# A change to a kernel

A Trainium2 kernel in raw Bass. Each change is traced through the code before it is run; then its result is given, and at the end why.

## The inputs

From the reference program:

~~~python
kernel_name = 'mk_seq_preln_d1_jaxref_r8_cdaf72'
_drawn_inputs = setup_inputs
def setup_inputs(seed: int=0):
    np.random.seed(seed)
    _w = jnp.asarray
    def _L0_attn_setup():
        import jax, jax.numpy as jnp
        import numpy as np
        E = 128
        H = 16
        HD = E // H
        MAX_REL = 20
        key = jax.random.key(seed)
        ks = jax.random.split(key, 12)
        B, S = (4, 128)
        def lin_w(k):
            return jax.random.normal(k, (E, E), dtype=jnp.float32) * (1.0 / np.sqrt(E))
        return {'hidden_states': jax.random.normal(ks[0], (B, S, E), dtype=jnp.float32), 'Wq': lin_w(ks[1]), 'bq': jnp.zeros((E,), jnp.float32), 'Wk': lin_w(ks[2]), 'bk': jnp.zeros((E,), jnp.float32), 'Wv': lin_w(ks[3]), 'bv': jnp.zeros((E,), jnp.float32), 'Wo': lin_w(ks[4]), 'bo': jnp.zeros((E,), jnp.float32), 'rel_k': jax.random.uniform(ks[5], (2 * MAX_REL + 1, HD), jnp.float32, -0.24, 0.24), 'rel_v': jax.random.uniform(ks[6], (2 * MAX_REL + 1, HD), jnp.float32, -0.24, 0.24)}
    _L0_attn_in = _L0_attn_setup()
    def _L0_ffn_setup():
        import jax, jax.numpy as jnp
        import numpy as np
        DIM = 128
        HIDDEN = 384
        SCALE = 1.0 / 127.0
        def _dequant(w_int, dtype):
            return w_int.astype(dtype) * jnp.asarray(SCALE, dtype)
        key = jax.random.key(seed)
        k_x, k_g, k_u, k_d = jax.random.split(key, 4)
        x = jax.random.normal(k_x, (4, 256, DIM), dtype=jnp.float32)
        w_gate = jax.random.randint(k_g, (HIDDEN, DIM), -127, 128, dtype=jnp.int32)
        w_up = jax.random.randint(k_u, (HIDDEN, DIM), -127, 128, dtype=jnp.int32)
        w_down = jax.random.randint(k_d, (DIM, HIDDEN), -127, 128, dtype=jnp.int32)
        return {'x': x, 'w_gate': w_gate, 'w_up': w_up, 'w_down': w_down}
    _L0_ffn_in = _L0_ffn_setup()
    _d = {'L0_attn_hidden_states': _L0_attn_in['hidden_states'], 'L0_attn_Wq': _L0_attn_in['Wq'], 'L0_attn_bq': _L0_attn_in['bq'], 'L0_attn_Wk': _L0_attn_in['Wk'], 'L0_attn_bk': _L0_attn_in['bk'], 'L0_attn_Wv': _L0_attn_in['Wv'], 'L0_attn_bv': _L0_attn_in['bv'], 'L0_attn_Wo': _L0_attn_in['Wo'], 'L0_attn_bo': _L0_attn_in['bo'], 'L0_attn_rel_k': _L0_attn_in['rel_k'], 'L0_attn_rel_v': _L0_attn_in['rel_v'], 'L0_ffn_w_gate': _L0_ffn_in['w_gate'], 'L0_ffn_w_up': _L0_ffn_in['w_up'], 'L0_ffn_w_down': _L0_ffn_in['w_down']}
    _x0 = _d['L0_attn_hidden_states']
    _d['L0_attn_hidden_states'] = jax.random.normal(jax.random.fold_in(jax.random.key(seed), 1), (16, 512, 128), dtype=_x0.dtype)
    del _x0
    return _d
def setup_inputs(seed=0):
    import zlib
    import numpy as np
    out = dict(_drawn_inputs(seed))
    spreads = {'L0_attn_bq': (0.0, 0.53),
     'L0_attn_bk': (0.0, 0.8),
     'L0_attn_bv': (0.0, 0.1),
     'L0_attn_bo': (0.0, 0.1)}
    factors = {'L0_attn_rel_k': 2.784}
    for name, (base, spread) in spreads.items():
        noise = np.random.default_rng([zlib.crc32(name.encode()), seed]).standard_normal(out[name].shape)
        drawn = base * np.exp(spread * noise) if base else spread * noise
        out[name] = jnp.asarray(drawn.astype(out[name].dtype))
    for name, factor in factors.items():
        out[name] = (out[name] * factor).astype(out[name].dtype)
    return out
~~~

## The kernel

This version passes the check below. Parts that the changes do not touch are left out, as marked.

~~~python
from contextlib import ExitStack
import numpy as np
import concourse.bass as bass
from concourse import mybir
F32 = mybir.dt.float32
BF16 = mybir.dt.bfloat16
I32 = mybir.dt.int32
ALU = mybir.AluOpType
ACT = mybir.ActivationFunctionType
AX_X, AX_XY = mybir.AxisListType.X, mybir.AxisListType.XY
ONES_BF16 = float(np.array([0x3F803F80], np.uint32).view(np.float32)[0])
P = 128
B, S, E = 16, 512, 128
H, HD = 16, 8
REL = 20
NREL = 2 * REL + 1
T = S // P
U = B * T
F = 384
FC = F // P
EPS = 1e-5
SLOTS = 6
K_SLOT = {0: (0, 3, 5), 1: (1, 4), 2: (2,)}
# ... lines 24 to 39 stand in the diff
NQ4 = 4
ZLO_0 = P + REL - QB
ZLO_W = ZLO_0 + P
ZHI_0 = -QB
ZHI_W = ZHI_0 + REL + P
EXT_0 = 176
EXT = 2 * EXT_0 + 1
VW = 2 * T * H * V16
VGW = VW + 4 * T * H
def bc(ap, axis, n):
    ap = ap.unsqueeze(axis)
    shape = list(ap.shape)
    shape[axis] = n
    return ap.to_broadcast(shape)
class At:
    def __init__(self, it, c, per, total):
        self.it, self.c, self.per, self.total = it, c, per, total
        self.fixed = isinstance(it, int)
    def plus(self, n):
        return At(self.it, self.c + n, self.per, self.total)
    def count(self, each=1, extra=0):
        return self.it * (self.per * each) + (self.c * each + extra)
    def even(self, n):
        return self.it * (self.per // (2 * n)) + self.c // (2 * n)
    def exists(self):
        return not self.fixed or 0 <= self.it * self.per + self.c < self.total
    def since(self, n):
        return not self.fixed or self.it * self.per + self.c >= n
# ... lines 68 to 75 left out
class Memory:
    def __init__(self, nc, ctx):
        self.nc, self.ctx = nc, ctx
    def sb(self, name, shape, dt=F32):
        return self.ctx.enter_context(self.nc.sbuf_tensor(name, shape, dt))
    def ps(self, name, shape, dt=F32):
        return self.ctx.enter_context(self.nc.psum_tensor(name, shape, dt))
    def sem(self, name):
        return self.ctx.enter_context(self.nc.semaphore(name))
def setup_constants(nc, m, k, d):
    s_ld, s_id, s_z, s_vg, s_v = (m.sem("su_" + n) for n in ("loaded", "pool", "zero", "values", "vector"))
    ones = m.sb("su_ones", [P, P])
# ... lines 88 to 98 left out
    def toeplitz_k(dst, width, origin):
        for j in range(QB):
            src = bass.AP(d["rkx"].tensor, EXT_0 - origin - j, [[0, SLOTS], [EXT, HD], [1, width]])
            loads.append((dst[QROW * j:QROW * j + OPR, :], src))
    def toeplitz_v(dst, nq, first):
        src = bass.AP(d["rvx"].tensor, (EXT_0 + first) * HD, [[HD, P], [1, nq * HD]])
# ... lines 105 to 119 left out
    with nc.Block() as block:
        @block.sync
        def _(sp):
            sp.wait_ge(s_z, 1)
            for dst, src in loads:
                sp.dma_start(dst, src).then_inc(s_ld, 16)
        @block.gpsimd
        def _(pool):
            n = 0
            def link(ins):
                nonlocal n
                n += 1
                ins.then_inc(s_id, 1)
                pool.wait_ge(s_id, n)
# ... lines 134 to 137 left out
            for b in range(WR):
                w = k["wmask"][b * WB * HD:(b + 1) * WB * HD, :]
                link(nc.gpsimd.affine_select(out=w, in_=ones[b * WB * HD:(b + 1) * WB * HD, 0:WB], compare_op=ALU.is_ge, fill=0.0,
                                             base=-HD * (WB - 1), pattern=[[HD, WB]], channel_multiplier=1))
                link(nc.gpsimd.affine_select(out=w, in_=w, compare_op=ALU.is_ge, fill=0.0,
# ... lines 143 to 157 stand in the diff
        @block.vector
        def _(dve):
            n = 0
            def link(ins):
                nonlocal n
                n += 1
                ins.then_inc(s_v, 1)
                dve.wait_ge(s_v, n)
# ... lines 166 to 173 stand in the diff
            link(nc.vector.tensor_scalar(z[:, ZLO_W:], z[:, ZLO_W:], rkj[:, 1:2], None, ALU.subtract))
            for part in range(PARTS):
                link(nc.vector.tensor_copy(zp[:, :], z[:, :]))
# ... lines 177 to 188 left out
                link(nc.vector.tensor_tensor(k["bv2"][:, side, :].rearrange("p (h d) -> p h d", d=HD),
                                             bvb[:, :].rearrange("p (h d) -> p h d", d=HD),
                                             bc(rvb[:, side, :], 1, H), ALU.add))
# ... lines 192 to 209 left out
        ins = nc.vector.bn_stats(tmp["st"][:, t, :], x[:, t, :])
# ... lines 211 to 213 left out
        ins = nc.vector.bn_aggr(tmp["mv"][:, t, :], tmp["st"][:, t, :])
    ins.then_inc(s_var, 1)
def inverse_deviation(nc, pool, k, tmp, at, s_var, s_eps, s_rstd):
    pool.wait_ge(s_var, at.count(1, 1))
    nc.gpsimd.tensor_tensor(tmp["std"][:, :], tmp["mv"][:, :, 1], k["eps"][:, 0:1].to_broadcast([P, T]), ALU.add).then_inc(s_eps, 1)
    pool.wait_ge(s_eps, at.count(1, 1))
    nc.gpsimd.tensor_tensor(tmp["rstd"][:, :], tmp["std"][:, :], k["root"][:, 0:1].to_broadcast([P, T]), ALU.pow).then_inc(s_rstd, 1)
def layernorm_rows(nc, x, xn, tmp):
    for t in range(T):
        ins = nc.vector.tensor_scalar(xn[:, t, :], x[:, t, :], tmp["mv"][:, t, 0:1], tmp["rstd"][:, t:t + 1],
                                      ALU.subtract, ALU.mult)
    return ins
# ... lines 226 to 237 stand in the diff
    xnT = m.sb("a_xnT", [P, S])
    QF = [m.sb(f"a_qf{p}", [P, S]) for p in range(2)]
    PB = [m.sb(f"a_parts{p}", [P, 2, PARTS, S], BF16) for p in range(2)]
    VT = k["vg"]
    VR = [m.sb(f"a_vr{p}", [P, S]) for p in range(2)]
# ... lines 243 to 249 left out
    PR = [m.ps(f"a_pr{p}", [P, 2, S]) for p in range(2)]
# ... lines 251 to 256 left out
    def at0(c):
        return At(0, c, 2, B)
    with nc.Block() as block:
        @block.sync
        def _(sp):
            def load_x(at):
                sp.dma_start(X[at.c % 2][:, :, :],
                             d["x"][bass.ds(at.count(), 1)].rearrange("o (t p) e -> p (o t) e", p=P)).then_inc(x_in[at.c % 2], 16)
            load_x(at0(0))
            load_x(at0(1))
            def step(at):
# ... lines 268 to 274 left out
                v, guard = (d[n][bass.ds(at.count(), 1)].rearrange("o p t -> p (o t)") for n in ("v", "guard"))
# ... lines 276 to 353 left out
        def _(act):
            def rows(at):
# ... lines 356 to 359 left out
            def part(at, n, part, bank):
# ... lines 361 to 403 left out
        def _(dve):
            def linker(at, done):
                def link(ins):
                    nonlocal done
                    done += 1
                    ins.then_inc(s["dv"], 1)
                    dve.wait_ge(s["dv"], at.count(NLINK, done))
# ... lines 411 to 413 left out
                def link(ins):
                    ins.then_inc(s["stats"], 1)
                    dve.wait_ge(s["stats"], at.count(1, 1))
# ... lines 417 to 426 left out
            def step(at):
# ... lines 428 to 435 left out
                nc.vector.tensor_tensor(dr[:, :], pd[:, :], db[:, 0, :], ALU.subtract).then_inc(s["dsplit"], 1)
# ... lines 437 to 451 left out
            run(dve, step, 2, B)
def stage_attend(nc, m, k, d):
# ... lines 454 to 483 stand in the diff
        return abs(t - i) <= 1
    def blocks(t, i, g):
# ... lines 486 to 497 stand in the diff
            def load_v(at):
                p = (at.c // T) % 2
                batch = bass.ds(at.it * 2 + at.c // T, 1)
                sp.dma_start(VR[p][:, :], d["v"][batch].rearrange("o p c -> (o p) c")).then_inc(v_in[p], 16)
                sp.dma_start(VG[p][:, VW:], d["guard"][batch].rearrange("o p c -> (o p) c")).then_inc(v_in[p], 16)
            def guard_rows(at):
                sp.wait_ge(s["mt_copied"], at.count(1, 1))
# ... lines 505 to 512 stand in the diff
            guard_rows(at0(0))
            def unit(at):
# ... lines 515 to 521 stand in the diff
                    sp.dma_start(d["xo"][bass.ds(at.count(1, -2), 1)].rearrange("o p c -> (o p) c"), XN[at.c % 2][:, :])\
                        .then_inc(xo_out[at.c % 2], 16)
                if at.plus(1).exists():
                    guard_rows(at.plus(1))
# ... lines 526 to 528 left out
                sp.dma_start(d["xo"][u], XN[u % 2][:, :]).then_inc(xo_out[u % 2], 16)
            for p in range(2):
# ... lines 531 to 598 stand in the diff
                v = VG[p][:, 0:VW].rearrange("p (s t h c) -> p s t h c", s=2, t=T, h=H)
                if t == 0 and at.since(1):
# ... lines 601 to 634 stand in the diff
                pe.wait_ge(s["mp_ready"], at.count(1, 1))
                nc.tensor.transpose(MIB, NP[:, :, :].rearrange("p c h -> p (c h)"), idb[:, :]).then_inc(s["mt_ready"], 1)
            def output_transposes(at):
                pe.wait_ge(s["xt_ready"], at.count(1, 1))
                for g in range(NQ4):
                    ins = nc.tensor.transpose(MI[:, g * P:(g + 1) * P], XT[:, g * P:(g + 1) * P], k["ident"][:, :])
# ... lines 641 to 658 stand in the diff
                        if c == 1:
# ... lines 660 to 695 stand in the diff
        def _(act):
            def exponentials(at, c):
# ... lines 698 to 714 stand in the diff
                    act.wait_ge(s["m_out"], at.count(16))
                nc.scalar.copy(MT[:, :], MI[0:6 * H, 0:P // 2].bitcast(BF16)).then_inc(s["mt_copied"], 1)
            def output_copy(at):
                act.wait_ge(s["pv_ready"], at.count(1, 1))
                if at.since(1):
                    act.wait_ge(s["xtt_ready"], at.count(1))
                nc.scalar.copy(XT[:, :], PV[:, :]).then_inc(s["xt_ready"], 1)
            guard_copy(at0(0))
# ... lines 723 to 731 stand in the diff
        @block.vector
# ... lines 733 to 766 stand in the diff
                dve.wait_ge(s["xtt_ready"], at.count(1, 1))
                v = MI[:, :].rearrange("p (n c) -> p n c", c=32)
                nc.vector.reciprocal(RD[:, :], v[:, :, HD]).then_inc(s["rd"], 1)
                dve.wait_ge(s["rd"], at.count(1, 1))
                if at.since(2):
                    dve.wait_ge(xo_out[at.c % 2], at.even(1) * 16)
# ... lines 773 to 798 stand in the diff
    XNT = [m.sb(f"c_xnT{p}", [P, S]) for p in range(2)]
    xn, fin, aT = m.sb("c_xn", [P, T, E]), m.sb("c_fin", [P, T, E]), m.sb("c_aT", [P, S])
    sg, hh = m.sb("c_sg", [P, FC, S]), m.sb("c_hh", [P, FC, S])
    tmp = {"st": m.sb("c_st", [P, T, 6]), "mv": m.sb("c_mv", [P, T, 2]), "std": m.sb("c_std", [P, T]),
           "rstd": m.sb("c_rstd", [P, T]), "gap": m.sb("c_gap", [P, 1])}
    pA, pT, py, po = (m.ps(f"c_p{n}", [P, S]) for n in ("a", "t", "y", "o"))
# ... lines 805 to 809 left out
    def at0(c):
        return At(0, c, 2, B)
    with nc.Block() as block:
        @block.sync
        def _(sp):
            def load(at):
                p = at.c % 2
                sp.dma_start(XA[p][:, :, :], d["xo"][bass.ds(at.count(T), T)].rearrange("t p e -> p t e")).then_inc(x_in[p], 16)
                sp.dma_start(X[p][:, :, :], d["x"][bass.ds(at.count(), 1)].rearrange("o (t p) e -> p (o t) e", p=P)).then_inc(x_in[p], 16)
            load(at0(0))
            load(at0(1))
            def step(at):
# ... lines 822 to 825 left out
                sp.dma_start(d["out"][bass.ds(at.count(), 1)].rearrange("o (t p) e -> p (o t) e", p=P), fin[:, :, :]).then_inc(s["out"], 16)
# ... lines 827 to 829 left out
        def _(pool):
            def biased(at):
                x = X[at.c % 2]
                pool.wait_ge(x_in[at.c % 2], at.even(1) * 32 + 32)
                nc.gpsimd.tensor_tensor(x[:, :, :], x[:, :, :], bc(k["bo"][:, :], 1, T), ALU.add).then_inc(s["xb"], 1)
# ... lines 835 to 928 left out
        def _(dve):
# ... lines 930 to 937 left out
                def link(ins):
                    ins.then_inc(s["dv"], 1)
                    dve.wait_ge(s["dv"], at.count(1, 1))
# ... lines 941 to 946 left out
            def hidden(at, c):
# ... lines 948 to 951 left out
                nc.vector.tensor_tensor(hh[:, c, :], sg[:, c, :], PU[(at.c * FC + c) % 2][:, :], ALU.mult).then_inc(s["hid"], 1)
            residual(at0(0))
            normalise(at0(0))
            def step(at):
# ... lines 956 to 966 left out
                nc.vector.tensor_tensor(fin[:, :, :], po[:, :].rearrange("p (t e) -> p t e", t=T), X1[at.c % 2][:, :, :],
                                        ALU.add).then_inc(s["fin"], 1)
            run(dve, step, 2, B)
def program(nc, d):
# ... lines 971 to 974 left out
    with ExitStack() as keep:
        m = Memory(nc, keep)
        k = {"ident": m.sb("ident", [P, P]), "wmask": m.sb("wmask", [P, WB]),
             "red": m.sb("red", [P, WR, V16]), "z": m.sb("z", [P, ZLO_W + ZHI_W], BF16),
             "tvd": m.sb("tvd", [P, P * HD]), "tvm": m.sb("tvm", [P, CW * HD]), "tvp": m.sb("tvp", [P, CW * HD]),
             "wq": m.sb("wq", [P, P]), "wk": m.sb("wk", [P, P]), "wv": m.sb("wv", [P, P]), "wo": m.sb("wo", [P, P]),
             "bq": m.sb("bq", [P, 1]), "bk0": m.sb("bk0", [P, 1]), "relend": m.sb("relend", [P, H]),
             "bv2": m.sb("bv2", [P, 2, P]), "bo": m.sb("bo", [P, P]), "relbd": m.sb("relbd", [P, 2, H * REL], BF16),
             "wg": m.sb("wg", [P, F]), "wu": m.sb("wu", [P, F]), "wd": m.sb("wd", [P, FC, P]),
# ... lines 984 to 991 stand in the diff
            with ExitStack() as ctx:
                stage(nc, Memory(nc, ctx), k, d)
def kernel(**inputs):
# ... lines 995 to 1001 left out
    arrays = {
# ... lines 1003 to 1007 left out
        "rkj": np.tile(rel_k[[0, NREL - 1]].T, (SLOTS, 1)),
# ... lines 1009 to 1019 left out
~~~

## The check

Each version is built for the chip and then run in the instruction-level simulator with its race detector on. The run must end, and the outputs must be finite and agree with the reference within bounds. A version can fail by a data race, a semaphore race, a deadlock, NaN or inf, wrong values, a read of memory that it has not written, or a refusal by the build. The simulator fills memory that was never written with NaN and refuses most reads of bytes that still belong to an earlier tile.

## Change 1, to the kernel above

~~~diff
--- before.py
+++ after.py
@@ -24,16 +24,20 @@
 Q_SLOT = {0: (0, 1, 2), 1: (3, 4), 2: (5,)}
 PARTS = 3
 OPR = SLOTS * HD
-GROW = 96
+HALF = 64
+HP = P // HALF
+HH = H // HP
+GROW = OPR
 DROW = GROW + 3
 ROWS = DROW + 3
 HG = 8
 NG = H // HG
 SUB = T * NG
+NBANK = 3
 QB = 2
 QROW = 64
 QROWS = QROW * (QB - 1) + OPR
-WB = 8
+WB = 4
 WR = P // (WB * HD)
 CW = -(-REL // WB) * WB
 V16 = 16
@@ -143,15 +147,10 @@
                                              base=HD * WB - 1, pattern=[[-HD, WB]], channel_multiplier=-1))
             link(nc.gpsimd.memset(k["red"][:, :, :], 0.0))
             for p in range(2):
-                nc.gpsimd.memset(k["q"][p][:, :, :].rearrange("p h t -> p (h t)").bitcast(F32), 0.0)
                 nc.gpsimd.memset(k["qd"][p][:, :, :].rearrange("p h t -> p (h t)").bitcast(F32), 0.0)
                 nc.gpsimd.memset(k["vg"][p][:, 0:VW], 0.0).then_inc(s_vg, 1)
         @block.scalar
         def _(act):
-            act.wait_ge(s_id, 1)
-            for lo, hi, value in ((0, GROW, 0.0), (GROW, P, 1.0)):
-                nc.scalar.activation(k["k"][1][lo:hi, :, :].rearrange("p h t -> p (h t)"),
-                                     ones[lo:hi, 0:1].to_broadcast([hi - lo, H * S]), ACT.Copy, scale=value)
             act.wait_ge(s_ld, 16 * len(loads))
             for dst, src in ((k["wg"][:, :], wgi[:, :]), (k["wu"][:, :], wui[:, :]), (k["wd"][:, :, :], wdi[:, :, :])):
                 nc.scalar.activation(dst, src, ACT.Copy, scale=float(np.float32(1.0 / 127.0)))
@@ -166,8 +165,9 @@
             for tile in (z, rkj, slot):
                 ins = nc.vector.memset(tile[:, :], 0.0)
             ins.then_inc(s_z, 1)
-            nc.vector.memset(k["k"][0][0:GROW, :, :], 0.0)
-            nc.vector.memset(k["k"][0][GROW:P, :, :].rearrange("p h t -> p (h t)").bitcast(F32), ONES_BF16)
+            for p in range(2):
+                nc.vector.memset(k["k"][p][:, :, :].rearrange("p h t -> p (h t)").bitcast(F32), ONES_BF16)
+                nc.vector.memset(k["q"][p][:, :, :].rearrange("p h t -> p (h t)").bitcast(F32), 0.0)
             dve.wait_ge(s_ld, 16 * len(loads))
             dve.wait_ge(s_id, 3 + 2 * WR + 1)
             link(nc.vector.tensor_scalar(z[:, 0:ZLO_W], z[:, 0:ZLO_W], rkj[:, 0:1], None, ALU.subtract))
@@ -226,12 +226,15 @@
 def load_score_operands(sp, k, d, batch, p):
     for name, dst, slots_of in (("kop", k["k"][p], K_SLOT), ("qop", k["q"][p], Q_SLOT)):
         for part, slots in slots_of.items():
-            src = d[name][bass.ds(batch, 1), part].rearrange("o (d h) t -> (o d) h t", h=H)
-            if name == "qop":
-                sp.dma_start(dst[slots[0] * HD:(slots[-1] + 1) * HD, :, :], bc(src, 0, len(slots))).then_inc(k["kq_in"][p], 16)
-            else:
-                for n in slots:
-                    sp.dma_start(dst[n * HD:(n + 1) * HD, :, :], src).then_inc(k["kq_in"][p], 16)
+            src = d[name][bass.ds(batch, 1), part].rearrange("o (d hh hp) t -> hp (o d) hh t", hp=HP, hh=HH)
+            for hp in range(HP):
+                row = HALF * hp
+                if name == "qop":
+                    sp.dma_start(dst[row + slots[0] * HD:row + (slots[-1] + 1) * HD, :, :],
+                                 bc(src[hp], 0, len(slots))).then_inc(k["kq_in"][p], 16)
+                else:
+                    for n in slots:
+                        sp.dma_start(dst[row + n * HD:row + (n + 1) * HD, :, :], src[hp]).then_inc(k["kq_in"][p], 16)
 def stage_project(nc, m, k, d):
     X = [m.sb(f"a_x{p}", [P, T, E]) for p in range(2)]
     xn = m.sb("a_xn", [P, T, E])
@@ -454,30 +457,33 @@
     K, Q, VG = k["k"], k["q"], k["vg"]
     QD = k["qd"]
     PR = [m.sb(f"b_p{p}", [P, T, H, P]) for p in range(2)]
-    WM = m.sb("b_wm", [P, 2, P // (2 * WR * WB), H, WB])
+    WM = m.sb("b_wm", [P, P // (WR * WB), H, WB])
     VR = [m.sb(f"b_vr{p}", [P, S]) for p in range(2)]
     XT = m.sb("b_xt", [P, NQ4 * P])
     XN = [m.sb(f"b_xn{p}", [P, E]) for p in range(2)]
     RD = m.sb("b_rd", [P, H])
     MX = [m.sb(f"b_mx{p}", [P, H]) for p in range(2)]
-    nm, r1, r2 = (m.sb(f"b_{n}", [P, H]) for n in ("nm", "r1", "r2"))
+    nm, r1 = (m.sb(f"b_{n}", [P, H]) for n in ("nm", "r1"))
     NP = m.sb("b_np", [P, 6, H], BF16)
     MT = m.sb("b_mt", [6 * H, P], BF16)
     idb = m.sb("b_idb", [P, P], BF16)
-    SC = [m.ps(f"b_s{p}", [P, 2, S]) for p in range(2)]
-    PA = [m.ps(f"b_a{p}", [P, S]) for p in range(2)]
+    SC = [m.ps(f"b_s{n}", [P, S]) for n in range(NBANK)]
+    PA = [m.ps(f"b_a{n}", [P, S]) for n in range(NBANK)]
     PV = m.ps("b_pv", [P, NQ4 * P])
     MI = m.ps("b_mi", [P, S])
     names = ("init", "a_ready", "a_used", "s_ready", "p_ready", "w_ready", "w_masked", "pv_ready", "xt_ready", "rd",
              "mp_ready", "mt_ready", "mt_copied", "xtt_ready", "norm", "m_out", "m_in", "xo_out0", "xo_out1",
-             "qd_ready", "v_ready", "dv", "v_in0", "v_in1")
+             "qd_ready", "v_ready", "guard", "v_in0", "v_in1")
     s = {n: m.sem("b_s_" + n) for n in names}
     v_in, xo_out = ([s[f"{n}{p}"] for p in range(2)] for n in ("v_in", "xo_out"))
     kq_in = k["kq_in"]
-    NKQ = PARTS + SLOTS
-    MCH = 6
+    NKQ = HP * (PARTS + SLOTS)
+    NGD = 3
+    NQD = HP * QB
     SCALE = float(1.0 / np.sqrt(np.float32(HD)))
     PER = 2 * T
+    LEAD = 2
+    UB = 2 * SUB
     def at0(c):
         return At(0, c, PER, U)
     def window(t, i):
@@ -486,12 +492,11 @@
         half = P // QB // 2
         near = {0: range(half * g, half * (g + 1)), -1: range(REL // QB), 1: range((P - REL) // QB, P // QB)}
         return near.get(t - i, range(0))
-    def row_heads(i, c):
-        other = (32, 48, 56, 40, 56, 24, 24, 40)
-        scores = [(2 if n // NG == i else 1) * H + len(blocks(n // NG, i, n % NG)) for n in range(SUB)]
-        work = np.cumsum([0] + [a + b for a, b in zip(scores, other)])
-        first, last = (int(round(H * w / work[-1])) for w in work[c:c + 2])
-        return range(first, last)
+    def bank_of(at, n):
+        return (at.c * UB + n) % NBANK
+    def freed(at, n):
+        n += at.c * UB
+        return at.it * (PER * UB) + (n - NBANK + 1 if n >= NBANK else 0)
     with nc.Block() as block:
         @block.sync
         def _(sp):
@@ -505,8 +510,9 @@
                 sp.dma_start(d["gt"][at.c % 2], MT[:, :]).then_inc(s["m_out"], 16)
                 sp.wait_ge(s["m_out"], at.count(16, 16))
                 p, i = (at.c // T) % 2, at.c % T
-                sp.dma_start(Q[p][GROW:ROWS, :, i * P:(i + 1) * P], d["gt"][at.c % 2].rearrange("(c h) q -> c h q", h=H))\
-                    .then_inc(s["m_in"], 16)
+                src = d["gt"][at.c % 2].rearrange("(c hh hp) q -> hp c hh q", hp=HP, hh=HH)
+                for hp in range(HP):
+                    sp.dma_start(Q[p][HALF * hp + GROW:HALF * hp + ROWS, :, i * P:(i + 1) * P], src[hp]).then_inc(s["m_in"], 16)
             load_v(at0(0))
             load_score_operands(sp, k, d, 1, 1)
             load_v(at0(T))
@@ -515,7 +521,7 @@
                 if at.c % T == 0 and at.since(T) and at.plus(T).exists():
                     sp.wait_ge(s["s_ready"], at.count(SUB))
                     load_score_operands(sp, k, d, at.it * 2 + at.c // T + 1, (at.c // T + 1) % 2)
-                    sp.wait_ge(s["w_ready"], at.count(2))
+                    sp.wait_ge(s["w_ready"], at.count(1))
                     load_v(at.plus(T))
                 if at.since(2):
                     sp.wait_ge(s["norm"], at.count(1, -1))
@@ -531,68 +537,121 @@
                 sp.wait_ge(xo_out[p], 16 * U // 2)
         @block.gpsimd
         def _(pool):
-            def unit(at):
+            def guard_parts(at):
                 p, i = (at.c // T) % 2, at.c % T
-                one = bc(k["one"][0:OPR, 0:1].to_broadcast([OPR, H]), 2, P // QB)
+                def link(n, ins):
+                    ins.then_inc(s["guard"], 1)
+                    pool.wait_ge(s["guard"], at.count(NGD, n))
+                pool.wait_ge(s["a_used"], at.count(H, H))
+                if i == 0:
+                    pool.wait_ge(v_in[p], (at.even(T) + 1) * 32)
+                if at.since(1):
+                    pool.wait_ge(s["mt_ready"], at.count(1))
+                nc.gpsimd.tensor_tensor(NP[:, 3:6, :], VG[p][:, VW + T * H:VGW].rearrange("p (c t h) -> p c t h", c=3, t=T)[:, :, i, :],
+                                        bc(k["one"][:, 0:1].to_broadcast([P, H]), 1, 3), ALU.mult)
+                link(1, nc.gpsimd.tensor_tensor(nm[:, :], MX[at.c % 2][:, :], VG[p][:, VW + i * H:VW + (i + 1) * H], ALU.subtract))
+                link(2, nc.gpsimd.tensor_tensor(NP[:, 0, :], nm[:, :], k["one"][:, 0:1].to_broadcast([P, H]), ALU.mult))
+                nc.gpsimd.tensor_tensor(r1[:, :], nm[:, :], NP[:, 0, :], ALU.subtract)
+                link(3, nc.gpsimd.tensor_tensor(NP[:, 1, :], nm[:, :], NP[:, 0, :], ALU.subtract))
+                nc.gpsimd.tensor_tensor(NP[:, 2, :], r1[:, :], NP[:, 1, :], ALU.subtract).then_inc(s["mp_ready"], 1)
+            def query_blocks(at):
+                p, i = (at.c // T) % 2, at.c % T
                 if i == 0:
                     pool.wait_ge(kq_in[p], (at.even(T) + 1) * (16 * NKQ))
                 if at.since(2):
                     pool.wait_ge(s["s_ready"], at.count(SUB, -SUB))
                 if i == 1:
                     pool.wait_ge(s["v_ready"], at.it * 2 + (at.c // T + 1))
-                for j in range(QB):
-                    src = Q[p][0:OPR, :, i * P + j:(i + 1) * P:QB]
-                    ins = nc.gpsimd.tensor_tensor(QD[at.c % 2][QROW * j:QROW * j + OPR, :, j:P:QB], src, one, ALU.mult)
-                ins.then_inc(s["qd_ready"], 1)
-                if i == 0:
-                    pool.wait_ge(s["qd_ready"], at.count(1, 1))
-                    pool.wait_ge(v_in[p], (at.even(T) + 1) * 32)
-                    for side in range(2):
-                        v = VG[p][:, side * VW // 2:(side + 1) * VW // 2].rearrange("p (t h c) -> p t h c", t=T, h=H)
-                        ins = nc.gpsimd.tensor_tensor(v[:, :, :, 0:HD], VR[p][:, :].rearrange("p (t h d) -> p t h d", t=T, h=H),
-                                                      bc(k["bv2"][:, side, :].rearrange("p (h d) -> p h d", h=H), 1, T), ALU.add)
-                    ins.then_inc(s["v_ready"], 1)
+                pool.wait_ge(s["mp_ready"], at.count(1, 1))
+                for hp in range(HP):
+                    one = bc(k["one"][HALF * hp:HALF * hp + OPR, 0:1].to_broadcast([OPR, HH]), 2, P // QB)
+                    for j in range(QB):
+                        src = Q[p][HALF * hp:HALF * hp + OPR, :, i * P + j:(i + 1) * P:QB]
+                        dst = QD[at.c % 2][QROW * j:QROW * j + OPR, :, :].rearrange("p (hh hp) t -> p hp hh t", hp=HP)[:, hp, :, j:P:QB]
+                        nc.gpsimd.tensor_tensor(dst, src, one, ALU.mult).then_inc(s["qd_ready"], 1)
+                        pool.wait_ge(s["qd_ready"], at.count(NQD, hp * QB + j + 1))
+            def values(at):
+                p = (at.c // T) % 2
+                pool.wait_ge(v_in[p], (at.even(T) + 1) * 32)
+                for side in range(2):
+                    v = VG[p][:, side * VW // 2:(side + 1) * VW // 2].rearrange("p (t h c) -> p t h c", t=T, h=H)
+                    ins = nc.gpsimd.tensor_tensor(v[:, :, :, 0:HD], VR[p][:, :].rearrange("p (t h d) -> p t h d", t=T, h=H),
+                                                  bc(k["bv2"][:, side, :].rearrange("p (h d) -> p h d", h=H), 1, T), ALU.add)
+                ins.then_inc(s["v_ready"], 1)
+            guard_parts(at0(0))
+            def unit(at):
+                query_blocks(at)
+                if at.c % T == 0:
+                    values(at)
+                if at.plus(1).exists():
+                    guard_parts(at.plus(1))
             run(pool, unit, PER, U)
         @block.tensor
         def _(pe):
-            def row_scores(at, heads):
+            def row_pair(at, hh, bank):
                 p, i = (at.c // T) % 2, at.c % T
-                if at.c % T == 0 and heads[0] == 0:
-                    pe.wait_ge(kq_in[p], (at.even(T) + 1) * (16 * NKQ))
-                for h in heads:
-                    if at.since(1) or h >= 2:
-                        pe.wait_ge(s["a_used"], at.count(H, h - 1))
-                    nc.tensor.matmul(PA[h % 2][:, :], Q[p][0:GROW, h, i * P:(i + 1) * P], K[p][0:GROW, h, :],
+                for hp in range(HP):
+                    r = slice(HALF * hp, HALF * hp + OPR)
+                    nc.tensor.matmul(PA[(bank + hp) % NBANK][:, :], Q[p][r, hh, i * P:(i + 1) * P], K[p][r, hh, :],
                                      start=True, stop=True).then_inc(s["a_ready"], 1)
+            def row_pair_ahead(at, hh):
+                v = at.plus(LEAD)
+                if v.c % T == 0 and hh == 0:
+                    pe.wait_ge(kq_in[(v.c // T) % 2], (v.even(T) + 1) * (16 * NKQ))
+                pe.wait_ge(s["a_used"], freed(at, 2 * hh + 1) + LEAD * H)
+                row_pair(v, hh, bank_of(at, 2 * hh))
+            def head_scores(at, c, hp, n, opens):
+                t, g, i, p = c // NG, c % NG, at.c % T, (at.c // T) % 2
+                rows = DROW if t <= i else ROWS
+                r = slice(HALF * hp, HALF * hp + rows)
+                out = SC[bank_of(at, 2 * c + n)]
+                if t == i:
+                    hhs, w, q0, col = range(HH), 32, 64 * g + 32 * n, lambda hh: (2 * hh + hp) * 32
+                elif window(t, i):
+                    hhs, w, q0, col = range(HH // NG * g, HH // NG * (g + 1)), 64, 64 * n, lambda hh: (2 * hh + hp - HG * g) * 64
+                else:
+                    hhs, w, q0, col = range(HH // NG * g, HH // NG * (g + 1)), P, 0, lambda hh: (hh - HH // NG * g) * P
+                return [(out[:, col(hh):col(hh) + w], K[p][r, hh, t * P:(t + 1) * P],
+                         Q[p][r, hh, i * P + q0:i * P + q0 + w], opens and hh == hhs[0]) for hh in hhs]
+            def both_halves(at, c, banks, opens):
+                halves = [head_scores(at, c, hp, banks[hp], opens) for hp in range(HP)]
+                for pair in zip(*halves):
+                    for o, lhs, rhs, first in pair:
+                        ins = nc.tensor.matmul(o, lhs, rhs, start=first, stop=True, skip_group_check=True)
+                return ins
+            def relative_scores(at, c):
+                t, g, i = c // NG, c % NG, at.c % T
+                if c == NG * max(i - 1, 0):
+                    pe.wait_ge(s["qd_ready"], at.count(NQD, NQD))
+                heads, nq = (range(H), 32) if t == i else (range(HG * g, HG * g + HG), 64)
+                for b in blocks(t, i, g):
+                    x0 = (ZLO_0 if t <= i else ZLO_W + ZHI_0) + (t - i) * P - QB * b
+                    out = SC[bank_of(at, 2 * c + QB * b // nq % 2)]
+                    o = out[:, :].rearrange("p (h q) -> p h q", q=nq)[:, :, QB * b % nq:QB * b % nq + QB]
+                    ins = nc.tensor.matmul(o, k["z"][0:QROWS, x0:x0 + P],
+                                           QD[at.c % 2][0:QROWS, heads[0]:heads[-1] + 1, b * QB:(b + 1) * QB],
+                                           start=False, stop=True, skip_group_check=True)
+                return ins
             def scores(at, c):
-                t, g, i, p = c // NG, c % NG, at.c % T, (at.c // T) % 2
-                out = SC[c % 2]
-                if at.since(1) or c >= 2:
-                    pe.wait_ge(s["p_ready"], at.count(SUB, c - 1))
+                t, i = c // NG, at.c % T
+                ahead = at.plus(LEAD).exists()
+                if at.since(1) or c >= 1:
+                    pe.wait_ge(s["p_ready"], freed(at, 2 * c + 1))
                 if c == 0:
-                    pe.wait_ge(s["m_in"], at.count(16, 16))
-                rows = DROW if t <= i else ROWS
-                for h in range(H) if t == i else range(HG * g, HG * g + HG):
-                    lhs, hh = K[p][0:rows, h, t * P:(t + 1) * P], h % HG
-                    if t == i:
-                        pieces = [(n, h * 32, 32, 64 * g + 32 * n) for n in range(2)]
-                    elif window(t, i):
-                        pieces = [(n, hh * 64, 64, 64 * n) for n in range(2)]
-                    else:
-                        pieces = [(hh // 4, hh % 4 * P, P, 0)]
-                    for n, col, width, q0 in pieces:
-                        ins = nc.tensor.matmul(out[:, n, col:col + width], lhs, Q[p][0:rows, h, i * P + q0:i * P + q0 + width],
-                                               start=col == 0, stop=True, skip_group_check=True)
-                if window(t, i):
-                    if c == NG * max(i - 1, 0):
-                        pe.wait_ge(s["qd_ready"], at.count(1, 1))
-                    heads, nq = (range(H), 32) if t == i else (range(HG * g, HG * g + HG), 64)
-                    for b in blocks(t, i, g):
-                        x0 = (ZLO_0 if t <= i else ZLO_W + ZHI_0) + (t - i) * P - QB * b
-                        o = out[:, QB * b // nq % 2, :].rearrange("p (h q) -> p h q", q=nq)[:, :, QB * b % nq:QB * b % nq + QB]
-                        ins = nc.tensor.matmul(o, k["z"][0:QROWS, x0:x0 + P],
-                                               QD[at.c % 2][0:QROWS, heads[0]:heads[-1] + 1, b * QB:(b + 1) * QB],
-                                               start=False, stop=True, skip_group_check=True)
+                    pe.wait_ge(s["m_in"], at.count(32, 32))
+                if not window(t, i):
+                    if ahead:
+                        row_pair_ahead(at, c)
+                    ins = both_halves(at, c, (0, 1), True)
+                elif ahead:
+                    both_halves(at, c, (0, 1), True)
+                    row_pair_ahead(at, c)
+                    both_halves(at, c, (1, 0), False)
+                    ins = relative_scores(at, c)
+                else:
+                    both_halves(at, c, (0, 1), True)
+                    relative_scores(at, c)
+                    ins = both_halves(at, c, (1, 0), False)
                 ins.then_inc(s["s_ready"], 1)
             def value_products(at, t):
                 i, p = at.c % T, (at.c // T) % 2
@@ -601,34 +660,32 @@
                     pe.wait_ge(s["xt_ready"], at.count(1))
                 if t == 0 and i == 0:
                     pe.wait_ge(s["v_ready"], at.it * 2 + (at.c // T + 1))
-                pe.wait_ge(s["p_ready"], at.count(SUB, NG * (t + 1)))
+                pe.wait_ge(s["p_ready"], at.count(UB, 2 * NG * (t + 1)))
                 for g in range(H // NQ4):
                     for a in range(NQ4):
                         h = NQ4 * a + g
                         nc.tensor.matmul(PV[32 * a:32 * a + V16, g * P:(g + 1) * P], v[:, 0 if t <= i else 1, t, h, :],
                                          PR[at.c % 2][:, t, h, :], start=(t == 0 and g == 0), stop=True,
                                          skip_group_check=True)
-            def relative_values(at, half):
+            def relative_values(at):
                 i = at.c % T
-                for n in range(P // (2 * WB)):
-                    qb = half * P // (2 * WB) + n
-                    jobs = [(i, k["tvd"], P - WB - WB * qb)]
-                    if i > 0 and qb < CW // WB:
-                        jobs.append((i - 1, k["tvm"], CW - WB - WB * qb))
-                    if i < T - 1 and qb >= (P - CW) // WB:
-                        jobs.append((i + 1, k["tvp"], P - WB - WB * qb))
-                    r0, grp = (n % WR) * WB * HD, n // WR
-                    for j, (t, tab, q0) in enumerate(jobs):
-                        ins = nc.tensor.matmul(MI[r0:r0 + WB * HD, grp * H * WB:(grp + 1) * H * WB],
-                                               tab[:, q0 * HD:(q0 + WB) * HD], PR[at.c % 2][:, t, :, qb * WB:(qb + 1) * WB],
-                                               start=j == 0, stop=j == len(jobs) - 1)
+                jobs = [(qb, i, k["tvd"], P - WB - WB * qb) for qb in range(P // WB)]
+                if i > 0:
+                    jobs += [(qb, i - 1, k["tvm"], CW - WB - WB * qb) for qb in range(CW // WB)]
+                if i < T - 1:
+                    jobs += [(qb, i + 1, k["tvp"], P - WB - WB * qb) for qb in range((P - CW) // WB, P // WB)]
+                for n, (qb, t, tab, q0) in enumerate(jobs):
+                    r0, grp = qb % WR * WB * HD, qb // WR
+                    ins = nc.tensor.matmul(MI[r0:r0 + WB * HD, grp * H * WB:(grp + 1) * H * WB],
+                                           tab[:, q0 * HD:(q0 + WB) * HD], PR[at.c % 2][:, t, :, qb * WB:(qb + 1) * WB],
+                                           start=n < WR, stop=True, skip_group_check=True)
                 ins.then_inc(s["w_ready"], 1)
             def relative_value_sums(at):
-                pe.wait_ge(s["w_masked"], at.count(2, 2))
+                pe.wait_ge(s["w_masked"], at.count(1, 1))
                 for b in range(WR):
                     for a in range(NQ4):
                         o = PV[32 * a:32 * a + V16, :].rearrange("p (h g b q) -> p h g b q", h=NQ4, b=WR, q=WB)[:, :, :, b, :]
-                        w = WM[:, :, :, NQ4 * a:NQ4 * a + NQ4, :].rearrange("p c g h q -> p h (c g) q")
+                        w = WM[:, :, NQ4 * a:NQ4 * a + NQ4, :].rearrange("p g h q -> p h g q")
                         ins = nc.tensor.matmul(o, k["red"][:, b, :], w, start=False, stop=True, skip_group_check=True)
                 ins.then_inc(s["pv_ready"], 1)
             def guard_transpose(at):
@@ -641,18 +698,19 @@
                 ins.then_inc(s["xtt_ready"], 1)
             MIB = MI[0:6 * H, 0:P // 2].bitcast(BF16)
             pe.wait_ge(s["init"], 1)
-            row_scores(at0(0), range(H))
-            guard_transpose(at0(0))
-            row_scores(at0(1), range(H))
+            pe.wait_ge(kq_in[0], 16 * NKQ)
+            for u in range(LEAD):
+                for hh in range(HH):
+                    n = H * u + 2 * hh
+                    if n >= 2:
+                        pe.wait_ge(s["a_used"], n - 1)
+                    row_pair(at0(u), hh, n)
+                if u == 0:
+                    guard_transpose(at0(0))
             def unit(at):
                 before = at.plus(-1)
                 for c in range(SUB):
-                    heads = row_heads(at.c % T, c) if at.plus(2).exists() else ()
-                    if heads:
-                        row_scores(at.plus(2), heads[:1])
                     scores(at, c)
-                    if heads[1:]:
-                        row_scores(at.plus(2), heads[1:2])
                     if before.exists():
                         if c == 0:
                             value_products(before, T - 1)
@@ -660,36 +718,29 @@
                             if at.since(2):
                                 pe.wait_ge(s["norm"], at.count(1, -1))
                             else:
-                                pe.wait_ge(s["mt_copied"], 2)
-                            relative_values(before, 0)
+                                pe.wait_ge(s["mt_copied"], 1)
+                            relative_values(before)
                         if c == 2:
-                            pe.wait_ge(s["w_masked"], before.count(2, 1))
-                            relative_values(before, 1)
-                        if c == 3:
                             relative_value_sums(before)
-                    if c == 3 and at.plus(1).exists():
+                    if c == 2 and at.plus(1).exists():
                         if not at.since(1):
                             pe.wait_ge(s["mt_copied"], 1)
                         guard_transpose(at.plus(1))
+                    if c == 3 and before.exists():
+                        if at.plus(1).exists():
+                            pe.wait_ge(s["mt_copied"], at.count(1, 2))
+                        output_transposes(before)
                     if c == 4:
-                        if before.exists():
-                            if at.plus(1).exists():
-                                pe.wait_ge(s["mt_copied"], at.count(1, 2))
-                            output_transposes(before)
                         value_products(at, 0)
                     if c == 5:
                         value_products(at, 1)
                     if c == 7:
                         value_products(at, 2)
-                    if heads[2:]:
-                        row_scores(at.plus(2), heads[2:])
             run(pe, unit, PER, U)
             end = at0(U - 1)
             value_products(end, T - 1)
             pe.wait_ge(s["norm"], U - 1)
-            relative_values(end, 0)
-            pe.wait_ge(s["w_masked"], 2 * U - 1)
-            relative_values(end, 1)
+            relative_values(end)
             relative_value_sums(end)
             output_transposes(end)
         @block.scalar
@@ -698,17 +749,20 @@
                 t, g, i = c // NG, c % NG, at.c % T
                 act.wait_ge(s["s_ready"], at.count(SUB, c + 1))
                 if c == 0 and at.since(2):
-                    act.wait_ge(s["w_ready"], at.count(2, -2))
-                out = PR[at.c % 2][:, t, HG * g:HG * g + HG, :]
-                if t == i:
-                    src = SC[c % 2][:, :, :].rearrange("p c (h q) -> p c h q", h=H)
-                    out = PR[at.c % 2][:, t, :, 64 * g:64 * g + 64].rearrange("p h (c q) -> p c h q", c=2)
-                elif window(t, i):
-                    src = SC[c % 2][:, :, :].rearrange("p c (h q) -> p c h q", h=HG)
-                    out = out.rearrange("p h (c q) -> p c h q", c=2)
-                else:
-                    src = SC[c % 2][:, :, :].rearrange("p c (h q) -> p (c h) q", q=P)
-                nc.scalar.activation(out, src, ACT.Exp, scale=SCALE).then_inc(s["p_ready"], 1)
+                    act.wait_ge(s["w_ready"], at.count(1, -1))
+                for n in range(2):
+                    src = SC[bank_of(at, 2 * c + n)][:, :]
+                    if t == i:
+                        src = src.rearrange("p (h q) -> p h q", h=H)
+                        q0 = 64 * g + 32 * n
+                        out = PR[at.c % 2][:, t, :, q0:q0 + 32]
+                    elif window(t, i):
+                        src = src.rearrange("p (h q) -> p h q", h=HG)
+                        out = PR[at.c % 2][:, t, HG * g:HG * (g + 1), 64 * n:64 * (n + 1)]
+                    else:
+                        src = src.rearrange("p (h q) -> p h q", q=P)
+                        out = PR[at.c % 2][:, t, HG * g + n:HG * (g + 1):HP, :]
+                    nc.scalar.activation(out, src, ACT.Exp, scale=SCALE).then_inc(s["p_ready"], 1)
             def guard_copy(at):
                 act.wait_ge(s["mt_ready"], at.count(1, 1))
                 if at.since(1):
@@ -723,9 +777,9 @@
             def unit(at):
                 for c in range(SUB):
                     exponentials(at, c)
-                    if c == 3 and at.plus(-1).exists():
+                    if c == 2 and at.plus(-1).exists():
                         output_copy(at.plus(-1))
-                    if c == 3 and at.plus(1).exists():
+                    if c == 2 and at.plus(1).exists():
                         guard_copy(at.plus(1))
             run(act, unit, PER, U)
             output_copy(at0(U - 1))
@@ -733,34 +787,19 @@
         def _(dve):
             nc.vector.memset(PV[:, :], 0.0)
             nc.vector.tensor_copy(idb[:, :], k["ident"][:, :]).then_inc(s["init"], 1)
-            def row_max(at, heads):
-                for h in heads:
+            def row_max(at, hh, bank):
+                for hp in range(HP):
+                    h = 2 * hh + hp
                     dve.wait_ge(s["a_ready"], at.count(H, h + 1))
-                    nc.vector.reduce_max(MX[at.c % 2][:, h:h + 1], PA[h % 2][:, :], AX_X).then_inc(s["a_used"], 1)
-            def link(at, n, ins):
-                ins.then_inc(s["dv"], 1)
-                dve.wait_ge(s["dv"], at.count(MCH - 1, n))
-            def guard_parts(at):
-                p, i = (at.c // T) % 2, at.c % T
-                dve.wait_ge(s["a_used"], at.count(H, H))
-                if i == 0:
-                    dve.wait_ge(v_in[p], (at.even(T) + 1) * 32)
-                if at.since(1):
-                    dve.wait_ge(s["mt_ready"], at.count(1))
-                g = VG[p][:, VW + i * H:VW + (i + 1) * H]
-                nc.vector.tensor_copy(NP[:, 3:6, :], VG[p][:, VW + T * H:VGW].rearrange("p (c t h) -> p c t h", c=3, t=T)[:, :, i, :])
-                link(at, 1, nc.vector.scalar_tensor_tensor(out=nm[:, :], in0=MX[at.c % 2][:, :], scalar=-1.0, in1=g,
-                                                           op0=ALU.mult, op1=ALU.subtract))
-                link(at, 2, nc.vector.tensor_copy(NP[:, 0, :], nm[:, :]))
-                link(at, 3, nc.vector.tensor_tensor(r1[:, :], nm[:, :], NP[:, 0, :], ALU.subtract))
-                link(at, 4, nc.vector.tensor_copy(NP[:, 1, :], r1[:, :]))
-                link(at, 5, nc.vector.tensor_tensor(r2[:, :], r1[:, :], NP[:, 1, :], ALU.subtract))
-                nc.vector.tensor_copy(NP[:, 2, :], r2[:, :]).then_inc(s["mp_ready"], 1)
-            def keep_values(at, half):
-                dve.wait_ge(s["w_ready"], at.count(2, half + 1))
+                    if h == 0 and at.since(2):
+                        dve.wait_ge(s["guard"], at.count(NGD, 1 - 2 * NGD))
+                    nc.vector.tensor_reduce(MX[at.c % 2][:, h:h + 1], PA[(bank + hp) % NBANK][:, :], AX_X, ALU.max,
+                                            negate=True).then_inc(s["a_used"], 1)
+            def keep_values(at):
+                dve.wait_ge(s["w_ready"], at.count(1, 1))
                 if at.since(1):
                     dve.wait_ge(s["pv_ready"], at.count(1))
-                nc.vector.tensor_tensor(WM[:, half, :, :, :].rearrange("p g h q -> p (g h) q"),
+                nc.vector.tensor_tensor(WM[:, :, :, :].rearrange("p g h q -> p (g h) q"),
                                         MI[:, :].rearrange("p (n q) -> p n q", q=WB),
                                         bc(k["wmask"][:, :], 1, S // WB), ALU.mult).then_inc(s["w_masked"], 1)
             def normalise(at):
@@ -773,26 +812,22 @@
                 xn = XN[at.c % 2][:, :].rearrange("p (a g d) -> p g a d", a=NQ4, d=HD)
                 nc.vector.tensor_tensor(xn, MI[:, :].rearrange("p (g a c) -> p g a c", g=NQ4, a=NQ4)[:, :, :, 0:HD],
                                         bc(RD[:, :].rearrange("p (g a) -> p g a", g=NQ4), 3, HD), ALU.mult).then_inc(s["norm"], 1)
-            row_max(at0(0), range(H))
-            guard_parts(at0(0))
-            row_max(at0(1), range(H))
+            for u in range(LEAD):
+                for hh in range(HH):
+                    row_max(at0(u), hh, H * u + 2 * hh)
             def unit(at):
                 before = at.plus(-1)
-                if at.plus(1).exists():
-                    guard_parts(at.plus(1))
                 for c in range(SUB):
-                    heads = row_heads(at.c % T, c) if at.plus(2).exists() else ()
-                    row_max(at.plus(2), heads[:2])
+                    if at.plus(LEAD).exists():
+                        row_max(at.plus(LEAD), c, bank_of(at, 2 * c))
                     if before.exists():
-                        if c in (1, 2):
-                            keep_values(before, c - 1)
-                        if c == 4:
+                        if c == 1:
+                            keep_values(before)
+                        if c == 3:
                             normalise(before)
-                    row_max(at.plus(2), heads[2:])
             run(dve, unit, PER, U)
             end = at0(U - 1)
-            keep_values(end, 0)
-            keep_values(end, 1)
+            keep_values(end)
             normalise(end)
 def stage_output(nc, m, k, d):
     XA, X, X1 = ([m.sb(f"c_{n}{p}", [P, T, E]) for p in range(2)] for n in ("xa", "x", "x1"))
@@ -984,8 +1019,8 @@
              "eps": m.sb("eps", [P, 1]), "root": m.sb("root", [P, 1]), "one": m.sb("one", [P, 1]),
              "minus": m.sb("minus", [P, P], BF16),
              "kq_in": [m.sem(f"kq_in{p}") for p in range(2)],
-             "k": [m.sb(f"k{p}", [P, H, S], BF16) for p in range(2)],
-             "q": [m.sb(f"q{p}", [P, H, S], BF16) for p in range(2)],
+             "k": [m.sb(f"k{p}", [P, HH, S], BF16) for p in range(2)],
+             "q": [m.sb(f"q{p}", [P, HH, S], BF16) for p in range(2)],
              "qd": [m.sb(f"qd{p}", [P, H, P], BF16) for p in range(2)],
              "vg": [m.sb(f"vg{p}", [P, VGW]) for p in range(2)]}
         for stage in (setup_constants, stage_project, stage_attend, stage_output):
~~~

### Trace

1. The hunks in order.
- Constants: `GROW` 96→48 (so `DROW` 51, `ROWS` 54), `HALF`=64, `HP`=2, `HH`=8, `NBANK`=3, `WB` 8→4 (so `WR`=4, `CW`=20).
- Setup: the pool memset of `q` and the scalar fill of `k[1]` go; DVE fills both `k` and both `q`.
- `load_score_operands`: heads split by parity into partitions 0 and 64.
- Attend buffers: three one-bank `SC`, three `PA`; `WM` loses a dimension; `r2` and `dv` go, `guard` arrives.
- Helpers `bank_of` and `freed` replace `row_heads`.
- SP: two `m_in` DMAs per unit, and `w_ready` once per unit.
- Pool: takes `guard_parts`, and splits the QD build by parity.
- PE: half-array scores, one-pass `relative_values`, a moved schedule.
- ACT: two exponentials per c. DVE: negated max, one `keep_values`.
- Program: `k` and `q` become [P, 8, 512].

2. Fills. Are rows 48..53 of each half defined? DVE writes every partition: `k` takes `ONES_BF16`, `q` takes 0. The loads cover rows 0..47 of each half and `guard_rows` covers 48..53. The removed scalar fill had only `act.wait_ge(s_id, 1)` with it, and the removed pool memset carried no increment. `dve.wait_ge(s_id, 3 + 2 * WR + 1)` scales with the `for b in range(WR)` links. The filling of `red` and the table origins are left out, so nothing is concluded from them.

3. Operand loads. Per batch: Q gives 3 parts × 2, K gives 6 slots × 2, 18 in all, and `NKQ = HP * (PARTS + SLOTS)` = 18. Source row d·16+2·hh+hp lands in partition 64·hp+8·slot+d, column block hh, which is what `row_pair` reads. The Q source is now (slots, 8, 8, 512) with a head step of two rows, so hh and t no longer merge as they did before. That is a DMA with one more dimension; the Trainium skill does not say that it is refused, and the printed lines do not settle it. It remains a doubt.

4. Capacity. PSUM: 3 + 3 + `PV` + `MI` = 8 banks, exactly the eight of a partition. In SBUF `k`, `q` and `WM` shrink while `red` grows by 128 bytes, so no sum is needed.

5. Bank rotation. One loop trip uses 8 × 16 = 128 slots, and 128 mod 3 = 2; does the restart at bank 0 overrun a reader? Slots 126, 127 use banks 0, 1, and the next trip's slots 0, 1 use 0, 1 again. For n < 3 `freed` returns `at.it * (PER * UB)`, meaning every earlier slot. At c=1, n=3 it returns 1 more: slot 3 needs slot 0 of this trip. At c=7 of unit 0, n=15 gives 13, and slot 15 follows slot 12. For `PA`, `+ LEAD * H` adds the 32 prologue heads; the prologue itself waits `n - 1`, enough for slot n+1 to follow n-2. DVE reads `(bank + hp) % NBANK`, the same bank. It closes on `freed`.

6. Two row tiles in one bank. The PSUM page of the Trainium skill warns that writes from different row tiles to one bank × quadrant collide. In `both_halves(at, c, (0, 1), True)` parity 0 goes to bank n=0 and parity 1 to n=1. The second pass swaps them. Can its first parity-0 matmul meet the last parity-1 matmul of the first pass, both in bank 1? With `ahead`, `row_pair_ahead` stands between: its parity-0 matmul streams 512 columns on the upper rows, against 32 or 64 columns left on the lower rows. Without it, `relative_scores` stands between, on rows 0..111, which takes both tiles. The row pair goes to two distinct `PA` banks. TensorE's matmuls complete in program order by the tensor engine page, so `s_ready` on the last one covers both halves.

7. Written bits in `SC`. Only the first hh of each half in pass one has `start=True`, each in its own bank, so each bank is cleared once. Pass two writes other columns. Without `ahead`, the relative matmuls come earlier: they overwrite clear columns, and pass two then adds. Columns: on the diagonal (2hh+hp)·32 for q0 = 64g+32n; in the window (2hh+hp−8g)·64; elsewhere (hh−4g)·128 with n = hp, unpacked by `HG * g + n:HG * (g + 1):HP`. The exponentials agree, head for head.

8. Guard path on Pool. `negate=True` should make MX the negative maximum, so `nm = MX - guard` equals the old −max − guard. `nm` is linked before use; `NP[:,0]` is linked; r1 and `NP[:,1]` are both complete at `link(3)`; the last operation carries `mp_ready`. All operands are SBUF, legal for Pool. MX reuse: for unit u DVE waits `at.count(NGD, 1 - 2 * NGD)` = 3u−5 = 3(u−2)+1, just the reading `nm` operation of unit u−2. `NP` reuse waits `mt_ready` ≥ u.

9. QD. `qd_ready` rises 4 per unit and PE waits 4(u+1). Reuse waits `s_ready` ≥ 8(u−1), so unit u−2 is finished. `one` starts on the same partition as its Q source, and the destination holds head 2hh+hp.

10. MI. In unit 1 the wait before `relative_values` drops from `mt_copied` 2 to 1. Can PE overwrite the guard transpose of unit 1 while ACT copies it? Unit 1's `scores(at, 0)` already waited `m_in` ≥ 64; those DMAs follow SP's `mt_copied` ≥ 2. The copy is therefore ordered before, by another path. Later units wait on `norm`. The transpose for u+1 at c=2 follows `w_masked`, so `keep_values` has read MI; `output_transposes` at c=3 waits for `mt_copied` ≥ u+2.

11. Relative values. The first four matmuls, qb 0..3, start partitions 0, 32, 64, 96, so `start=n < WR` clears each quadrant of the bank once. 8 groups × 64 columns = 512. The previous-tile table offsets run 16 down to 0 for qb 0..4; the next-tile ones do the same for 27..31. `WM` is [8, 16, 4] and `PV` columns are (h, g, b, q) with query (4g+b)·4+q, matching qb = 4·grp+b.

12. Deadlock trial. Unit u, c=1: PE issues row pair 1, DVE takes its maxima, PE does `relative_values`, DVE masks. c=2: PE sums, ACT finishes exponentials 4 and 5 and then `output_copy`; PE's guard transpose needs Pool's `guard_parts(u+1)`, whose `a_used` 16(u+2) was met in unit u−1. c=3: scores wait p_ready slot 4, which ACT issued before its copies; normalise follows the transposes. Prologue: of the maxima, PE's transpose needs only unit 0's 16. The last unit skips lead work, and `end` waits `norm` U−1. No cycle appears.

13. Remaining reuse. `PR`: ACT waits `w_ready` ≥ u−1, hence unit u−2 done. `load_v` waits `w_ready` ≥ u, after the last value products of the old batch. For `value_products`, t=2 at c=7 needs 12 exponentials, those of c ≤ 5. The two `m_in` DMAs cannot mix with the next unit's, because that unit's transpose follows PE's earlier `m_in` wait.

14. Weighing. No fault is established. The riskiest new access is the bank swap in the second `both_halves`, closed by `row_pair_ahead` or `relative_scores` standing between. The remaining doubt is a build refusal of the four-dimensional broadcast load of step 3, and after it the unseen setup of `red`. The forecast is that the version passes.

Verdict before the run: it passes the check (chance of passing: 68 in 100).

### Result

The version failed with a data race.

~~~text
PsumBankConflict: PSUM bank conflict (core 0): PE WRITE(b_s1) and the earlier PE WRITE(b_s1) both use PSUM bank 1, partitions 0-31, and nothing orders them: the earlier instruction is PE instruction #433 and engine PE is only synchronized with PE instructions through #417. PSUM collision: two Tensor Engine matmuls from different row tiles (stationary operands at SBUF partitions 64 and 0, tiling mode 64x128) write the same PSUM bank quadrant (partitions 0-127 and 0-127) without ordering. The PE array runs different row tiles of one tiling mode concurrently; on trn2 this is NRT error 1004 (PSUM_COLLISION) at 4 or more fp32 columns per matmul and silently wrong sums at 1-2 columns.
Prior Instruction I-2318 :  PE Matmult out=[dt.float32@b_s1_set+480:[[512, 128], [1, 32]]] in=[dt.bfloat16@q0_set+265760:[[4096, 51], [1, 32]], dt.bfloat16@k0_set+265728:[[4096, 51], [1, 128]]] start_tensor_calc=False stop_tensor_calc=True tile_size=(64, 128) tile_position=(64, 0) 
Current Instruction I-2322 :  PE Matmult out=[dt.float32@b_s1_set:[[512, 128], [1, 32]]] in=[dt.bfloat16@q0_set+32:[[4096, 51], [1, 32]], dt.bfloat16@k0_set:[[4096, 51], [1, 128]]] start_tensor_calc=False stop_tensor_calc=True tile_size=(64, 128) tile_position=(0, 0) 
  Fi
~~~

## Trying a fix

The message names two matmuls of the first subtile's `both_halves` calls (unit 0, c=0). The earlier, PE #433, is the last of pass one: hh=7, hp=1, stationary rows from partition 64, `b_s1` column 480. The current one is the first of pass two: hh=0, hp=0, rows from partition 0, `b_s1` column 0. `row_pair_ahead` waits only for `a_used` 32, the prologue's maxima, which reaches #417; the 16 matmuls of pass one are #418 to #433. Its own pair goes to `PA` and orders nothing. Step 6 relied on instructions standing between. The swap `(1, 0)` set it off, in bank 0 too, and the `else` branch has the same gap. With this layout a repair must supply a completion wait or an explicit drain before each second pass; a count of the first passes serves both branches and keeps the layout.

~~~diff
--- before.py
+++ after.py
@@ -474,5 +474,5 @@
     names = ("init", "a_ready", "a_used", "s_ready", "p_ready", "w_ready", "w_masked", "pv_ready", "xt_ready", "rd",
              "mp_ready", "mt_ready", "mt_copied", "xtt_ready", "norm", "m_out", "m_in", "xo_out0", "xo_out1",
-             "qd_ready", "v_ready", "guard", "v_in0", "v_in1")
+             "qd_ready", "v_ready", "guard", "half", "v_in0", "v_in1")
     s = {n: m.sem("b_s_" + n) for n in names}
     v_in, xo_out = ([s[f"{n}{p}"] for p in range(2)] for n in ("v_in", "xo_out"))
@@ -495,4 +495,8 @@
     def bank_of(at, n):
         return (at.c * UB + n) % NBANK
+    def first_passes(at, c):
+        trip = sum(window(n // NG, u % T) for u in range(PER) for n in range(SUB))
+        done = sum(window(n // NG, u % T) for u in range(at.c + 1) for n in range(SUB if u < at.c else c + 1))
+        return at.it * trip + done
     def freed(at, n):
         n += at.c * UB
@@ -645,11 +649,13 @@
                     ins = both_halves(at, c, (0, 1), True)
                 elif ahead:
-                    both_halves(at, c, (0, 1), True)
+                    both_halves(at, c, (0, 1), True).then_inc(s["half"], 1)
                     row_pair_ahead(at, c)
+                    pe.wait_ge(s["half"], first_passes(at, c))
                     both_halves(at, c, (1, 0), False)
                     ins = relative_scores(at, c)
                 else:
-                    both_halves(at, c, (0, 1), True)
+                    both_halves(at, c, (0, 1), True).then_inc(s["half"], 1)
                     relative_scores(at, c)
+                    pe.wait_ge(s["half"], first_passes(at, c))
                     ins = both_halves(at, c, (1, 0), False)
                 ins.then_inc(s["s_ready"], 1)
~~~

The increment sits on the last matmul of pass one, and matmuls complete in program order, so the wait covers both banks before the swap. Each unit adds 4, 6, 6, 4 counts for i = 0 to 3, hence 40 per trip of eight units and 320 in all. The wait needs only earlier PE work, so it adds no cycle. The risk left is a later fault that this one hid, such as the relative matmuls' change of tile size or the Pool path. Chance of passing: 72 in 100.

The patched version passed the check.

The pass confirms that the two waits on `half` satisfy the race detector and that the Pool guard path, the MI schedule and the bank rotation work with them; the patched version was not run on a chip. The patch cures the fault with a completion wait before each second pass. It gives up any overlap of that pass with its first pass. The `else` branch's wait was not tested alone. The try's statements that this branch "has the same gap" and that a repair "must" wait or drain before each second pass are therefore not shown: there, full-array matmuls of `relative_scores` stand between the passes, and no run tells whether they are order enough.

## Why change 1 failed

The rule, in the message and on the PSUM page of the Trainium skill, is that different row tiles of one tiling mode may run concurrently and must not write one bank together, so software has to synchronize them. Before the change every score matmul started at partition 0 and used 96 to 112 rows, hence a single row tile, and queue order was enough.

On a chip, overlap means error 1004 at these 32 columns. For this pair, though, a 512-column matmul on partition 0's row tile comes first, so whether they would overlap is unclear (not run).

The trace in hindsight. Step 6 went wrong. It posed exactly this pair and then closed it with "its parity-0 matmul streams 512 columns on the upper rows, against 32 or 64 columns left on the lower rows". That is an estimate of duration, taken for an order. Its remark that matmuls "complete in program order" is true and serves `s_ready`, but it cannot close this pair, since ordered completion does not exclude overlap: the tensor engine page of the Trainium skill describes row tiles that start about 4 ns apart and run concurrently. Reading `scores` for a `pe.wait_ge` tied to the first pass would have found none. Step 14 repeated the closure.

The branch without `ahead` was also closed without a wait, by `relative_scores` standing between on both tiles; the message does not report that branch. Step 3's doubt about a build refusal is answered, since the failing version already reached simulation. The recounted bank numbers of step 5 and the waits of steps 8 to 10 hold.

To carry over. When a change splits matmuls into row tiles and lets a second tile of the same tiling mode write a PSUM bank and quadrant that the first tile wrote, look for a semaphore wait, direct or by way of another engine, or an explicit drain, that orders the second write after the first one's completion; program order or a long matmul on one of the row tiles in between does not count as one.
